# A change to a kernel

A Trainium2 kernel in raw Bass. Each change is traced through the code before it is run; then its result is given, and at the end why.

## The inputs

The reference program's inputs, by name, type and shape:

~~~text
x: float32 [16, 128, 256]
ctx_1024: float32 [16, 128, 256]
mask_1x1xSxS2_if1: int32 [1, 1, 128, 128]
mask_BxSxS2_fk0: float32 [16, 128, 128]
g_xattn: float32 [2]
g_ffn: float32 [2]
L0_xattn_Wq: float32 [256, 256]
L0_xattn_bq: float32 [256]
L0_xattn_Wk: float32 [256, 256]
L0_xattn_bk: float32 [256]
L0_xattn_Wv: float32 [256, 256]
L0_xattn_bv: float32 [256]
L0_xattn_Wo: float32 [256, 256]
L0_xattn_bo: float32 [256]
L0_ffn_Wg: float32 [8, 256, 256]
L0_ffn_Wu: float32 [8, 256, 256]
L0_ffn_Wd: float32 [8, 256, 256]
L0_ffn_Wr: float32 [256, 8]
L0_ffn_temperature: float32 [1]
L1_xattn_Wq: float32 [256, 256]
L1_xattn_bq: float32 [256]
L1_xattn_Wk: float32 [256, 256]
L1_xattn_bk: float32 [256]
L1_xattn_Wv: float32 [256, 256]
L1_xattn_bv: float32 [256]
L1_ffn_wg: float32 [256, 8]
L1_ffn_w1: float32 [8, 256, 1024]
L1_ffn_w2: float32 [8, 1024, 256]
~~~

## The kernel

This version passes the check below. Parts that the changes do not touch are left out, as marked.

~~~python
import math
from contextlib import ExitStack
import numpy as np
import concourse.bass as bass
from concourse import mybir
ALU = mybir.AluOpType
ACT = mybir.ActivationFunctionType
AX = mybir.AxisListType
F32 = mybir.dt.float32
F32R = mybir.dt.float32r
BF16 = mybir.dt.bfloat16
I32 = mybir.dt.int32
P = 128
B, S, D = 16, 128, 256
K2 = D // P
H, DH = 16, 16
T = B * S
GB = 4
G = B // GB
GT = GB * S
UNITS = 2 * B
# ... lines 22 to 26 left out
NH = B // 2
STEPS = B + 5
F1 = 1024
CAP = T // E
# ... lines 31 to 56 left out
        self.sem, self.per = sem, per
    def credit(self, eng):
        eng.sem_inc(self.sem, self.per)
    def now(self, g, n):
        return g * self.per + (self.per + n)
# ... lines 62 to 65 left out
class Steps(Signal):
    def __init__(self, sem, per):
        super().__init__(sem, per)
        self.last = 0
    def done(self, ins):
        ins.then_inc(self.sem, 1)
        self.last += 1
        return self.last
def block_kernel(nc, x, ctxT, maskf, mask0, gx, gf, wa0, bcols, bv0, bo0, w0, wrs, temp, wa1, bv1,
                 w1, w2, const, out, slots, kept):
    with ExitStack() as ctx:
        def sem(name):
            return ctx.enter_context(nc.semaphore(name))
        def sb(name, cols, dt=F32):
            return ctx.enter_context(nc.sbuf_tensor(name, [P, cols], dt))
        psum = ctx.enter_context(nc.psum_tensor("psum", [P, 8, 512], F32))
        ps = psum
        MX, ST, TL, GA, UP, DN = 0, 2, 4, 5, 6, 7
        x_all = sb("x_all", B * ROW).rearrange("p (t c) -> p t c", c=ROW)
# ... lines 85 to 136 left out
        w4 = [[w.rearrange("p (a n) -> p a n", a=2) for w in pair(2 * 2048)] for _ in range(2)]
        diT = [[w.rearrange("p (k c) -> p k c", k=K2) for w in pair(K2 * CAP)] for _ in range(2)]
        h4 = [[w.rearrange("p (f c) -> p f c", f=8) for w in pair(8 * CAP)] for _ in range(2)]
# ... lines 140 to 194 left out
        tok_idx = sb("tok_idx", B, I32)
# ... lines 196 to 199 left out
        raw4 = [fcut(4096).rearrange("p (a n) -> p a n", a=2) for _ in range(2)]
        xd = [fcut(D) for _ in range(2)]
        yo = [[fcut(D) for j in range(2)] for i in range(2)]
# ... lines 203 to 213 left out
        def alone(eng):
            eng.sem_inc(s_passed, 1)
# ... lines 216 to 254 left out
        s_disp = sem("rows_dispatched")
        c3_hi, c3_lo = signal("ctx3_high", 1), signal("ctx3_low", 1)
        na, nat = signal("xn2_ready", GB), signal("xn2_transposed", GB)
        na_hi, na_lo = signal("xn2T_high", 2), signal("xn2T_low", 2)
        nb, nbt = signal("xn3_ready", GB), signal("xn3_transposed", GB)
        nb_hi, nb_lo = signal("xn3T_high", 2), signal("xn3T_low", 2)
        pk3, pv3, pq3 = signal("k1_projected", 2), signal("v1_projected", 2), signal("q1_projected", 2)
        k1_ok, v1_ok, q1_ok = signal("k1_ready", 2), signal("v1_ready", 2), signal("q1_ready", 2)
        s1 = signal("scores1_ready", 1)
        s1m, m1 = signal("scores1_masked", 1), signal("max1_ready", 1)
        e1 = signal("probs1_ready", GB)
        t1 = signal("probs1_transposed", 1)
        p1_ok = signal("probs1T_ready", 1)
        a1 = signal("attn1_ready", 2)
        x3 = signal("x3_ready", GB)
        l1, l1c, l1t = signal("logits1_ready", 1), signal("logits1_copied", 1), signal("logits1_transposed", 1)
        ex1, r1e = signal("gate_shift_ready", 1), signal("gate_exp_ready", 1)
        oh1, loc1 = signal("onehot_ready", 1), signal("places_ready", 1)
# ... lines 273 to 279 stand in the diff
        xd_t = signal("slots_transposed", 2)
        di_hi, di_lo = signal("slotsT_high", 2), signal("slotsT_low", 2)
        h1, h1_hi, h1_lo = signal("hidden_ready", 16), signal("hidden_high", 16), signal("hidden_low", 16)
        d4 = signal("expert1_out_ready", 2)
        y4 = signal("rows_out_ready", 2)
# ... lines 285 to 290 stand in the diff
            return t[:, :, 2 * c * P:(2 * c + 2) * P].rearrange("p k (b t) -> p b k t", b=2)
        def slot_cols(t):
            return t.rearrange("p k (b t) -> p b k t", b=2)
        def in_bank(i):
            return ps[:, i, :].rearrange("p (b k t) -> p b k t", b=2, k=K2)
        def halves(i):
            return ps[:, i, :].rearrange("p (m t) -> p m t", m=2)
        def front(i):
            return ps[:, i, 0:2 * P].rearrange("p (k t) -> p k t", k=K2)
        def x1_bank(b):
            return DN if b < GB - 1 else TL
        def experts_of(b):
            return 2 * (b - GB) - 1, 2 * (b - GB)
        def routed_at(b):
            return b // GB - 1 if b % GB == 0 and 0 < b // GB <= G else None
        def norm_at(b):
# ... lines 307 to 316 left out
        def _(sp):
# ... lines 318 to 338 left out
            for i, b in enumerate((bv0, bo0, bv1)):
# ... lines 340 to 347 left out
            x_load(2, 4, B)
# ... lines 349 to 367 left out
            def ctx_load(g):
                sp.wait_ge(c3_lo.sem, c3_lo.before(g, 1))
                alone(sp)
                sp.wait_ge(c3_hi.sem, c3_hi.before(g, 1))
                alone(sp)
                sp.dma_start(c_in, ctxT[:, bass.ds(g * GT, GT)].rearrange("(k p) t -> p k t", p=P)).then_inc(s_c3, 16)
            def mask_load(g):
                sp.wait_ge(s1m.sem, s1m.before(g, 1))
                alone(sp)
                sp.dma_start(mask, maskf[bass.ds(g * GB, GB)].rearrange("b q k -> q b k")).then_inc(s_m3, 16)
            def base_out(g):
                sp.wait_ge(x3.sem, x3.now(g, GB))
                alone(sp)
                sp.dma_start(out[bass.ds(g * GB, GB)].rearrange("b s d -> s b d"), x_all[:, bass.ds(g * GB, GB), 0:D]
                             ).then_inc(s_base, 16)
            def load4(i, e):
                sp.dma_start(raw4[i][:, 0, :].rearrange("p (k n) -> p k n", k=K2),
                             w1[e].rearrange("e (k p) n -> p (e k) n", p=P)).then_inc(s_raw4[i], 16)
                sp.dma_start(raw4[i][:, 1, :].rearrange("p (f n) -> p f n", f=8),
                             w2[e].rearrange("e (f p) n -> p (e f) n", p=P)).then_inc(s_raw4[i], 16)
            for b in range(STEPS):
                h = (b + 1) // 2 + 1
                if b == STEPS - 3:
                    sp.wait_ge(pv, B)
# ... lines 392 to 398 left out
                    if 0 <= n < E:
                        keep(n)
                    if E <= n + 2 < NF:
                        gate_up_load(n + 2)
                    if E <= n + 1 < NF:
                        down_load(n + 1)
            sp.wait_ge(hl, 2 * NF)
            mask_load(0)
            with sp.Fori(0, G - 1) as g:
                ctx_load(g + 1)
                mask_load(g + 1)
                base_out(g)
            sp.wait_ge(c3_lo.sem, c3_lo.total(G))
            sp.wait_ge(s1m.sem, s1m.total(G))
            load4(0, slice(0, 1))
            base_out(G - 1)
# ... lines 415 to 424 stand in the diff
                    sp.wait_ge(w4_hi.sem, w4_hi.now(g, 2 * i + 2))
                    alone(sp)
                    sp.wait_ge(w4_l1.sem, w4_l1.now(g, i + 1))
                    alone(sp)
                    sp.wait_ge(w4_l2.sem, w4_l2.now(g, i + 1))
                    alone(sp)
                    load4(i, bass.ds(2 * g + 2 + i, 1))
        @block.scalar
        def _(act):
            for s in (c3_hi,):
                s.credit(act)
            def ctx_high(h):
                act.wait_ge(s_c[h % 2], 16 * (h // 2) + 16)
                if h >= 2:
                    act.wait_ge(pj_k, 2 * (h - 2) + 2)
                    act.wait_ge(pj_v, h - 1)
                act.activation(cH[h % 2][0], c_half[h % 2], ACT.Copy).then_inc(c_hi, 1)
            def xn_high(h, bank):
# ... lines 443 to 445 left out
                act.activation(slot_cols(xH[h % 2][0]), in_bank(bank), ACT.Copy).then_inc(xt_hi, 1)
            def k_high(h, bank):
                act.wait_ge(pj_k, 2 * h + 2)
                for m in range(2):
# ... lines 450 to 452 left out
                    act.activation(kT[h % 2][0][:, m, :], halves(bank)[:, m, :], ACT.Identity, bias=biasc[:, 2 + m:3 + m]
                                   ).then_inc(k_hi, 1)
            def q_high(h, bank):
                act.wait_ge(pj_q, 2 * h + 2)
                for m in range(2):
                    if h >= 2:
                        act.wait_ge(sc_q, 4 * (h - 1))
                    act.activation(qT[h % 2][:, m, :], halves(bank)[:, m, :], ACT.Identity, bias=biasc[:, m:m + 1]
# ... lines 461 to 553 left out
            for b in range(GB, STEPS):
# ... lines 555 to 559 left out
                if b <= B:
# ... lines 561 to 563 left out
                if b < B:
# ... lines 565 to 569 left out
                if b <= B:
# ... lines 571 to 578 left out
                if b < B:
# ... lines 580 to 584 left out
                if b <= B and group is None:
# ... lines 586 to 599 left out
                if runs(fb):
                    h_high(fb, 1)
                if group is not None:
                    sigmoid_exp(group)
            for s in (w4_hi, na_hi, nb_hi, k1_ok, q1_ok, e1, p1_ok, l1c, r1e):
                s.credit(act)
            def split(g, i, a):
                act.wait_ge(s_raw4[i], 32 * g + 32)
                if not isinstance(g, int) or (g, i) != (0, 0):
                    act.wait_ge(d4.sem, d4.before(g, i + 1))
                act.activation(w4[i][0][:, a, :], raw4[i][:, a, :], ACT.Copy).then_inc(w4_hi.sem, 1)
            def turn3(ga, gb, gn):
                if gb is not None:
                    act.wait_ge(t1.sem, t1.now(gb, 1))
                    act.wait_ge(a1.sem, a1.before(gb, 2))
                    act.activation(p1T, ps[:, 4, :].rearrange("p (b q) -> p b q", b=GB), ACT.Copy).then_inc(p1_ok.sem, 1)
# ... lines 616 to 621 stand in the diff
                        act.wait_ge(pq3.sem, pq3.before(ga, 2))
                        act.activation(two_seqs(xnT[0], c), in_bank(2 + c), ACT.Copy).then_inc(na_hi.sem, 1)
                    for m in range(2):
                        act.wait_ge(pk3.sem, pk3.now(ga, m + 1))
                        act.wait_ge(s1.sem, s1.before(ga, 1))
                        act.activation(k1[:, m, :], ps[:, m, :], ACT.Identity, bias=biasc[:, 6 + m:7 + m]).then_inc(k1_ok.sem, 1)
                    for m in range(2):
                        act.wait_ge(pq3.sem, pq3.now(ga, m + 1))
                        act.activation(q1[:, m, :], ps[:, m, :], ACT.Identity, bias=bq1s[:, m:m + 1], scale=1.0 / 16
                                       ).then_inc(q1_ok.sem, 1)
                if gb is not None:
                    for c in range(2):
                        act.wait_ge(nbt.sem, nbt.now(gb, 2 * c + 2))
                        act.wait_ge(l1.sem, l1.before(gb, 1))
                        act.activation(two_seqs(xnT_b[0], c), in_bank(6 + c), ACT.Copy).then_inc(nb_hi.sem, 1)
                if gn is not None:
# ... lines 638 to 642 left out
                if ga is not None:
                    act.wait_ge(m1.sem, m1.now(ga, 1))
                    act.wait_ge(x3.sem, x3.before(ga, GB))
# ... lines 646 to 660 left out
                act.wait_ge(h1.sem, h1.before(g, 8 * i + 8))
                act.activation(slot_cols(diT[i][0]), in_bank(6 + i), ACT.Copy).then_inc(di_hi.sem, 1)
            def hidden(g, i, f):
                if f == 0:
                    act.wait_ge(d4.sem, d4.before(g, i + 1))
                act.wait_ge(h1.sem, h1.now(g, 8 * i + f + 1))
                act.activation(h4[i][0][:, f, :], ps[:, f % 4, 0:CAP], ACT.Relu).then_inc(h1_hi.sem, 1)
            def turn(g, last):
                for i in range(2):
                    nxt = (g, 1) if i == 0 else (g + 1, 0)
                    more = i == 0 or not last
                    for f in range(8):
                        hidden(g, i, f)
                        if more and f == 1:
                            split(*nxt, 0)
# ... lines 676 to 682 stand in the diff
            turn(E // 2 - 1, True)
        @block.vector
        def _(dve):
            su = s_setup
            for s in (na, dsa):
                s.credit(dve)
            def step(ins):
                dve.wait_ge(vs.sem, vs.done(ins))
            def weights_low(n):
                m = ORDER0[n]
                dve.wait_ge(s_wa_hi, n + 1)
                dve.tensor_tensor(wa[1][:, m, :, :], wa0_raw[:, m, :, :], wa[0][:, m, :, :], ALU.subtract).then_inc(s_wa_lo, 1)
            def constants_ready():
                dve.wait_ge(s_const, 16)
                su.done(dve.tensor_copy(parity[:, 1:2], cst[:, C_ODD:C_ODD + 1]))
                su.done(dve.tensor_scalar(parity[:, 0:1], cst[:, C_ODD:C_ODD + 1], -1.0, 1.0, ALU.mult, ALU.add))
                su.done(dve.tensor_scalar(neg_ident[:, :], ident, -1.0, None, ALU.mult))
                su.done(dve.tensor_copy(ident_b[:, :], ident))
            def masks_ready():
                dve.wait_ge(s_mask0, 16)
                su.done(dve.tensor_scalar(hide, mask0_raw, 0.0, HIDDEN, ALU.is_equal, ALU.mult))
                su.done(dve.tensor_scalar(ones_r[:, :], ident, 0.0, 1.0, ALU.mult, ALU.add))
                su.done(dve.memset(ones_b[:, :], 1.0))
                su.done(dve.tensor_copy(tri_b[:, :], cst[:, C_TRI:C_TRI + P]))
            def values_ready():
                for p in range(2):
                    su.done(dve.memset(v0[p][:, :, :, DH + 1:32], 0.0))
                    su.done(dve.memset(v0[p][:, :, :, DH:DH + 1], 1.0))
# ... lines 711 to 713 left out
            def fill_ready():
                su.done(dve.memset(fill[:, 0:ROW - 1], 0.0))
                dve.memset(fill[:, ROW - 1:ROW], float(2 * T)).then_inc(s_fill, 1)
            def small_ready():
                for i in range(2):
                    su.done(dve.memset(wr[i].bitcast(F32), 0.0))
                dve.wait_ge(su.sem, su.last)
                su.done(dve.tensor_copy(wr[0][:, :, :, 0:E], wr_raw))
                su.done(dve.memset(ones_before[:, :], 0.0))
                su.done(dve.tensor_copy(tokn[:, :], cst[:, C_TOK:C_TOK + 2 * GB]))
                su.done(dve.tensor_scalar(bq1s[:, :], biasc[:, 4:6], 1.0 / 16, None, ALU.mult))
                su.done(dve.reciprocal(scal[:, 5:6], scal[:, 4:5]))
                dve.wait_ge(su.sem, su.last)
                dve.tensor_tensor(wr[1][:, :, :, 0:E], wr_raw, wr[0][:, :, :, 0:E], ALU.subtract).then_inc(s_wr, 1)
# ... lines 728 to 732 left out
            def normalise(b, n, dst, done):
                dve.tensor_scalar(dst, x_all[:, b, 0:D], mv[:, n, 0:1], rstd[:, n:n + 1], ALU.subtract, ALU.mult
                                  ).then_inc(done, 1)
            def moments0(h):
                dve.wait_ge(s_x[min(h, 2)], 16)
                for i in range(2):
                    vs.done(dve.bn_stats(stats[:, i, :], x_all[:, 2 * h + i, 0:D]))
                dve.wait_ge(vs.sem, vs.last)
                for i in range(2):
                    vs.done(dve.bn_aggr(mv[:, i, :], stats[:, i, :]))
                dve.wait_ge(vs.sem, vs.last)
# ... lines 744 to 754 left out
            def xn_low(h, bank):
                dve.wait_ge(xt_hi, h + 1)
                dve.tensor_tensor(slot_cols(xH[h % 2][1]), in_bank(bank), slot_cols(xH[h % 2][0]), ALU.subtract).then_inc(xt_lo, 1)
            def k_low(h, bank):
                dve.wait_ge(k_hi, 2 * h + 2)
                for m in range(2):
                    dve.scalar_tensor_tensor(kT[h % 2][1][:, m, :], halves(bank)[:, m, :], biasc[:, 2 + m:3 + m],
                                             kT[h % 2][0][:, m, :], ALU.add, ALU.subtract).then_inc(k_lo, 1)
            def v_add(h, bank):
                dve.wait_ge(pj_v, h + 1)
                dve.tensor_tensor(v0[h % 2][:, :, :, 0:DH], ps[:, bank, :].rearrange("p (b h d) -> p b h d", b=2, d=DH),
                                  bv0r.rearrange("p (o h d) -> p o h d", o=1, d=DH).to_broadcast([P, 2, H, DH]), ALU.add
                                  ).then_inc(v_ok, 1)
            def q_low(h, bank):
                dve.wait_ge(q_hi, 2 * h + 2)
                for m in range(2):
                    if h:
                        dve.wait_ge(q_m, 4 * (h - 1) + 2 * m + 2)
                    dve.scalar_tensor_tensor(qL[:, m, :], halves(bank)[:, m, :], biasc[:, m:m + 1], qT[h % 2][:, m, :],
                                             ALU.add, ALU.subtract).then_inc(q_lo, 1)
# ... lines 775 to 794 left out
            def o_low(b):
                dve.wait_ge(oT_hi, b + 1)
                dve.tensor_tensor(oT[1], front(TL), oT[0], ALU.subtract).then_inc(oT_lo, 1)
# ... lines 798 to 820 left out
            def x1_low(b):
                dve.wait_ge(x1_hi, b + 1)
                sel = slice(b % GB * P, (b % GB + 1) * P)
                dve.tensor_tensor(xnF[b // GB % 2][1][:, :, sel], front(x1_bank(b)), xnF[b // GB % 2][0][:, :, sel],
                                  ALU.subtract).then_inc(x1_lo, 1)
# ... lines 826 to 830 left out
            def h_low(n, m):
                i = 2 * n + m
                dve.wait_ge(hh, i + 1)
                dve.tensor_tensor(hT[n % 2][1][:, m, :], gu[i % 2], hT[n % 2][0][:, m, :], ALU.subtract).then_inc(hl, 1)
            def accumulate(n, half):
# ... lines 836 to 841 left out
                for j in range(2):
                    t = 2 * half + j
                    ins = dve.scalar_tensor_tensor(x_all[:, g * GB + t, 0:D], ps[:, DN, j * D:(j + 1) * D],
                                                   w_exp[g % 2][:, t, e:e + 1], x_all[:, g * GB + t, 0:D], ALU.mult, ALU.add)
                    if j:
                        ins.then_inc(ac, 1)
                    else:
                        vs.done(ins)
# ... lines 850 to 853 left out
            def seq(ins):
                dve.wait_ge(re_step.sem, re_step.done(ins))
# ... lines 856 to 900 left out
            def x_norm3(g):
                dsa.last = 0
                if isinstance(g, int):
                    dve.wait_ge(ac, 2 * E)
                    dve.wait_ge(x1t, B)
# ... lines 906 to 910 left out
            def moments3(steps, g, half):
                for b in range(GB):
                    alone(dve)
                    steps.done(dve.bn_stats(st3[:, half * GB + b, :], x_of(g, b)))
                dve.wait_ge(steps.sem, steps.now(g, steps.last))
                for b in range(GB):
                    alone(dve)
                    steps.done(dve.bn_aggr(mv3[:, half * GB + b, :], st3[:, half * GB + b, :]))
                dve.wait_ge(steps.sem, steps.now(g, steps.last))
            def root3(steps, g, half):
                sel = slice(half * GB, (half + 1) * GB)
                reciprocal_root(dve, lambda ins: dve.wait_ge(steps.sem, steps.now(g, steps.done(ins))),
                                mv3[:, sel, 1:2].rearrange("p n o -> p (n o)"), rstd3[:, sel], newton3[:, sel])
            def normalise3(g, b, half, xn3, turned, sig):
# ... lines 925 to 927 left out
                dve.tensor_scalar(xn3[b], x_of(g, b), mv3[:, n, 0:1], rstd3[:, n:n + 1], ALU.subtract, ALU.mult
# ... lines 929 to 940 left out
            dve.wait_ge(su.sem, su.last)
# ... lines 942 to 977 left out
            for b in range(GB, STEPS):
# ... lines 979 to 981 left out
                if b < B:
# ... lines 983 to 985 left out
                if b <= B:
# ... lines 987 to 991 left out
                if b <= B:
# ... lines 993 to 1004 left out
                if b <= B:
# ... lines 1006 to 1008 left out
                if b <= B:
# ... lines 1010 to 1015 left out
                if b + 1 < B:
                    maximum(2 * b + 2)
                if group is not None or b % 2 and b <= B:
# ... lines 1019 to 1025 left out
                if b <= B and group is None and b % 2 == 0:
# ... lines 1027 to 1038 left out
                    else:
                        q_low(nxt, TL)
                if runs(fb):
                    h_mult(fb, 1)
                if group is not None:
                    routing_z(group)
                if ahead:
                    if b % 2:
                        xn_low(nxt, TL)
                    else:
                        v_add(nxt, TL)
                if runs(fb):
                    h_low(fb, 1)
                if group is not None:
                    distance(group)
                if runs(fb - 1):
# ... lines 1055 to 1060 stand in the diff
                def seqb(ins):
                    dve.wait_ge(dsb.sem, dsb.now(gb, dsb.done(ins)))
                if gb is not None:
                    dve.wait_ge(e1.sem, e1.now(gb, GB))
                    seqb(dve.reciprocal(gsc, sum1))
                    seqb(dve.tensor_scalar(gsc, gsc, tgate[:, 1:2], None, ALU.mult))
                if ga is not None:
                    for c in range(2):
                        dve.wait_ge(na_hi.sem, na_hi.now(ga, c + 1))
                        dve.tensor_tensor(two_seqs(xnT[1], c), in_bank(2 + c), two_seqs(xnT[0], c), ALU.subtract
                                          ).then_inc(na_lo.sem, 1)
                if gb is not None:
                    for b in range(GB):
                        dve.wait_ge(a1.sem, a1.now(gb, b // 2 + 1))
                        dve.scalar_tensor_tensor(x_of(gb, b), ps[:, 6 + b // 2, (b % 2) * D:(b % 2 + 1) * D], gsc[:, b:b + 1],
                                                 x_of(gb, b), ALU.mult, ALU.add).then_inc(x3.sem, 1)
                    dve.wait_ge(x3.sem, x3.now(gb, GB))
                    moments3(dsb, gb, 1)
                    root3(dsb, gb, 1)
                    for b in range(GB):
                        normalise3(gb, b, 1, xn_b, nbt, nb)
                if ga is not None:
                    for c in range(2):
                        dve.wait_ge(pv3.sem, pv3.now(ga, c + 1))
                        dve.wait_ge(a1.sem, a1.before(ga, 2))
                        dve.tensor_tensor(v1[:, 2 * c:2 * c + 2, :], ps[:, 2 + c, :].rearrange("p (b n) -> p b n", b=2),
                                          bv1r.rearrange("p (o n) -> p o n", o=1).to_broadcast([P, 2, D]), ALU.add
                                          ).then_inc(v1_ok.sem, 1)
                if gb is not None:
                    seqb(dve.tensor_copy(x_all[:, bass.ds(gb * GB, GB), D:D + 1], rstd3[:, GB:2 * GB].rearrange("p (b o) -> p b o", o=1)))
                    seqb(dve.scalar_tensor_tensor(x_all[:, bass.ds(gb * GB, GB), D + 1:D + 2], mv3[:, GB:2 * GB, 0:1], -1.0,
                                                  rstd3[:, GB:2 * GB].rearrange("p (b o) -> p b o", o=1), ALU.mult, ALU.mult))
                    seqb(dve.tensor_copy(x_all[:, bass.ds(gb * GB, GB), D + 3:D + 4], tokn[:, 0:GB].rearrange("p (b o) -> p b o", o=1)))
                    for c in range(2):
# ... lines 1095 to 1100 stand in the diff
                    dve.wait_ge(t1.sem, t1.before(ga, 1))
                    dve.scalar_tensor_tensor(sc1, mask, NEG, ps[:, 4, :].rearrange("p (b k) -> p b k", b=GB), ALU.mult, ALU.add
                                             ).then_inc(s1m.sem, 1)
                    dve.wait_ge(s1m.sem, s1m.now(ga, 1))
                    dve.wait_ge(e1.sem, e1.before(ga, GB))
                    dve.tensor_reduce(nmax, sc1, AX.X, ALU.max).then_inc(dsm.sem, 1)
                    dve.wait_ge(dsm.sem, dsm.now(ga, 1))
                    dve.tensor_scalar(nmax, nmax, -1.0, None, ALU.mult).then_inc(m1.sem, 1)
                lp = ps[:, 5, 0:GB * E].rearrange("p (b e) -> p b e", e=E)
                top, rank, gate, row, place, own = (r3s[i] for i in range(6))
                def over8(col):
                    return col.rearrange("p (t o) -> p t o", o=1).to_broadcast([P, GB, E])
                def pick_expert():
                    dve.wait_ge(l1t.sem, l1t.now(gb, 1))
                    seqb(dve.tensor_reduce(top, lp, AX.X, ALU.max))
                    seqb(dve.tensor_tensor(r3[0], lp, over8(top), ALU.is_equal))
# ... lines 1117 to 1119 left out
                    dve.tensor_tensor(r3[2], lp, over8(top), ALU.subtract).then_inc(ex1.sem, 1)
                    dve.wait_ge(ex1.sem, ex1.now(gb, 1))
                    dve.tensor_tensor(oh_b[:, :, :], r3[0], over8(rank), ALU.is_equal).then_inc(oh1.sem, 1)
                def pick_place():
# ... lines 1124 to 1126 left out
                    seqb(dve.scalar_tensor_tensor(row, rank, -float(CAP), own, ALU.mult, ALU.add))
# ... lines 1128 to 1135 left out
                    seqb(dve.tensor_tensor(row, row, place, ALU.add))
                    seqb(dve.scalar_tensor_tensor(row, place, float(CAP), row, ALU.is_lt, ALU.mult))
                    dve.tensor_tensor(tok_idx[:, bass.ds(gb * GB, GB)], row, tokn[:, GB:2 * GB], ALU.add).then_inc(dest.sem, 1)
                    dve.wait_ge(dest.sem, dest.now(gb, 1))
                    seqb(dve.tensor_tensor(ones_before[:, :], ones_before[:, :], counted[:, :], ALU.add))
                    seqb(dve.tensor_scalar(tokn[:, :], tokn[:, :], float(GT), None, ALU.add))
                if ga is not None:
                    mask_and_max()
                if gn is not None:
                    x_norm3(gn)
                if gb is not None:
                    pick_expert()
                    pick_place()
                assert dsb.last in (0, DSB), dsb.last
            turn3(0, None, 1)
            with dve.Fori(0, G - 2) as g:
                turn3(g + 1, g, g + 2)
            turn3(G - 1, G - 2, None)
# ... lines 1154 to 1159 stand in the diff
                        else xs[:, 4 * g + 2 * i + j, :]
                    dve.wait_ge(xd_t.sem, xd_t.now(g, 1) if i else xd_t.before(g, 2))
                    dve.tensor_scalar(xd[j], row[:, 0:D], row[:, D:D + 1], row[:, D + 1:D + 2], ALU.mult, ALU.add
                                      ).then_inc(xd_ok.sem, 1)
            def slots_low(g, i):
                dve.wait_ge(di_hi.sem, di_hi.now(g, i + 1))
                dve.tensor_tensor(slot_cols(diT[i][1]), in_bank(6 + i), slot_cols(diT[i][0]), ALU.subtract
                                  ).then_inc(di_lo.sem, 1)
            def split_w2(g, i):
                dve.wait_ge(w4_hi.sem, w4_hi.now(g, 2 * i + 2))
                dve.tensor_tensor(w4[i][1][:, 1, :], raw4[i][:, 1, :], w4[i][0][:, 1, :], ALU.subtract).then_inc(w4_l2.sem, 1)
            def hidden_low(g, i, f):
# ... lines 1172 to 1186 stand in the diff
                for i in range(2):
# ... lines 1188 to 1203 stand in the diff
            with dve.Fori(0, E // 2 - 1) as g:
                turn(g, False)
            turn(E // 2 - 1, True)
        @block.tensor
        def _(pe):
            for s in (nat, pv3):
                s.credit(pe)
            THREE = ((0, 0), (0, 1), (1, 0))
            def product(dst, left, right, last_of=None):
                n = 0
                for k in range(K2):
                    for i, j in THREE:
                        mm = pe.matmul(dst, left(i, k), right(j, k), start=(n == 0), stop=(n == 3 * K2 - 1))
                        n += 1
                return mm
            def k_project(h, bank):
                pe.wait_ge(c_hi, h + 1)
                pe.wait_ge(c_lo, h + 1)
                for m in range(2):
                    product(ps[:, bank, m * HT:(m + 1) * HT], lambda i, k: wa[i][:, 1, k, m * P:(m + 1) * P],
                            lambda j, k: cH[h % 2][j][:, k, :]).then_inc(pj_k, 1)
            def v_project(h, bank):
                pe.wait_ge(c_lo, h + 1)
                for s in range(2):
                    mm = product(ps[:, bank, s * D:(s + 1) * D], lambda i, k: cH[h % 2][i][:, k, s * P:(s + 1) * P],
                                 lambda j, k: wa[j][:, 2, k, :])
                mm.then_inc(pj_v, 1)
            def xn_transpose(h, bank):
                pe.wait_ge(ln0, 2 * h + 2)
                for s in range(2):
                    for k in range(K2):
                        mm = pe.transpose(ps[:, bank, s * 256 + k * P:s * 256 + (k + 1) * P], xn0[s][:, k * P:(k + 1) * P], ident)
                mm.then_inc(xt_tr, 1)
            def q_project(h, bank):
                pe.wait_ge(xt_lo, h + 1)
                for m in range(2):
                    product(ps[:, bank, m * HT:(m + 1) * HT], lambda i, k: wa[i][:, 0, k, m * P:(m + 1) * P],
# ... lines 1241 to 1255 left out
            def scores_for_max(u):
# ... lines 1257 to 1261 left out
                for m in range(2):
                    for j in range(2):
                        r = 32 * (2 * gp + j)
                        mm = pe.matmul(ps[:, MX + j, m * 256:(m + 1) * 256], qT[h % 2][r:r + 32, m, t:t + P],
                                       kM[h % 2][r:r + 32, m, :, t:t + P], start=False, stop=True, skip_group_check=True)
                mm.then_inc(sc_q, 1)
# ... lines 1268 to 1280 left out
            def shift(u):
                pe.wait_ge(dg, u + 1)
                for j in range(2):
                    mm = pe.matmul(ps[:, ST + j, :], ones_r[:, :], diag[:, 4 * j:4 * j + 4, :],
                                   start=False, stop=True, skip_group_check=True)
                mm.then_inc(sc_k, 1)
# ... lines 1287 to 1294 left out
            def values(b):
# ... lines 1296 to 1306 left out
                for gp in range(2):
                    for j in range(2):
                        c = 2 * gp + j
                        for s in range(4):
                            head = (s // 2) * 8 + c * 2 + s % 2
                            mm = pe.matmul(ps[32 * s:32 * s + 32, TL, c * P:(c + 1) * P], v0[h % 2][:, b % 2, head, :],
                                           probs[gp][:, 4 * j + s, :], start=True, stop=True, skip_group_check=True)
                mm.then_inc(pv, 1)
            def o_transpose(b):
                pe.wait_ge(o_raw, b + 1)
                for c in range(4):
                    mm = pe.transpose(ps[:, TL, c * P:(c + 1) * P], oT_raw[:, c, :], ident)
                mm.then_inc(o_tr, 1)
            def o_back(b):
                pe.wait_ge(o_n, b + 1)
                for k in range(K2):
                    mm = pe.transpose(ps[:, TL, k * P:(k + 1) * P], o_tok[:, k * P:(k + 1) * P], ident)
                mm.then_inc(o_nt, 1)
# ... lines 1325 to 1327 left out
            def x1_transpose(b):
# ... lines 1329 to 1331 left out
                for k in range(K2):
                    mm = pe.transpose(ps[:, x1_bank(b), k * P:(k + 1) * P], xn1[:, k * P:(k + 1) * P], ident)
                mm.then_inc(x1t, 1)
# ... lines 1335 to 1351 left out
            def down(n, half):
# ... lines 1353 to 1360 left out
                for j in range(2):
                    t = 2 * half + j
                    mm = product(ps[:, DN, j * D:(j + 1) * D], lambda a, k: hT[n % 2][a][:, k, t * P:(t + 1) * P],
                                 lambda c, k: w2s[n % 2][c][:, GU + k * D:GU + (k + 1) * D])
                mm.then_inc(dn, 1)
# ... lines 1366 to 1368 left out
            def logits0_transpose(g):
                pe.wait_ge(lgc, g + 1)
                for t in range(GB):
                    mm = pe.transpose(ps[:, MX + 1, t * E:(t + 1) * E], lgT[0:E, t * P:(t + 1) * P], ident[0:E, 0:E])
                mm.then_inc(lgt, 1)
# ... lines 1374 to 1387 left out
            def first_piece(b, bank):
                h = (b + 1) // 2 + 1
                if b % 2:
                    k_project(h, bank)
                else:
                    q_project(h, bank)
            def second_piece(b, bank):
                h = (b + 1) // 2 + 1
                if b % 2:
                    xn_transpose(h, bank)
                else:
                    v_project(h, bank)
# ... lines 1400 to 1422 left out
            for b in range(GB, STEPS):
                fa, fb = experts_of(b)
                nxt = (b + 1) // 2 + 1
                if 1 <= b <= B:
                    values(b - 1)
                if b < B:
# ... lines 1429 to 1431 left out
                if 1 <= b <= B:
# ... lines 1433 to 1435 left out
                if 1 <= b <= B:
# ... lines 1437 to 1442 left out
                if 1 <= b <= B:
# ... lines 1444 to 1446 left out
                if b < B:
# ... lines 1448 to 1465 left out
                elif b <= B:
# ... lines 1467 to 1492 left out
            pe.wait_ge(x1_lo, B)
            pe.wait_ge(r_z, G)
            pe.wait_ge(s_wa1_lo, 1)
            def turn3(ga, gb):
                def transposes3(g, b, xn3, bank, sig, done):
                    pe.wait_ge(sig.sem, sig.now(g, b + 1))
                    for k in range(K2):
                        mm = pe.transpose(ps[:, bank + b // 2, (b % 2) * 256 + k * P:(b % 2) * 256 + (k + 1) * P],
                                          xn3[b][:, k * P:(k + 1) * P], ident)
                    mm.then_inc(done.sem, 1)
                if gb is not None:
                    for b in range(GB):
                        pe.wait_ge(e1.sem, e1.now(gb, b + 1))
                        mm = pe.transpose(ps[:, 4, b * P:(b + 1) * P], sc1[:, b, :], ident)
                    mm.then_inc(t1.sem, 1)
                def k1_project():
                    pe.wait_ge(c3_hi.sem, c3_hi.now(ga, 1))
                    pe.wait_ge(c3_lo.sem, c3_lo.now(ga, 1))
                    pe.wait_ge(q1_ok.sem, q1_ok.before(ga, 2))
# ... lines 1512 to 1516 left out
                if ga is not None:
                    pe.wait_ge(v1_ok.sem, v1_ok.before(ga, 2))
                    for b in range(GB):
                        transposes3(ga, b, xn_a, 2, na, nat)
                if gb is not None:
# ... lines 1522 to 1525 left out
                    for b in range(GB):
                        mm = pe.matmul(ps[:, 6 + b // 2, (b % 2) * D:(b % 2 + 1) * D], p1T[:, b, :], v1[:, b, :], start=True, stop=True)
                        if b % 2:
                            mm.then_inc(a1.sem, 1)
                if ga is not None:
                    if gb is not None:
                        k1_project()
                    pe.wait_ge(na_hi.sem, na_hi.now(ga, 2))
                    pe.wait_ge(na_lo.sem, na_lo.now(ga, 2))
                    for c in range(2):
                        for i in range(2):
                            b = 2 * c + i
                            mm = product(ps[:, 2 + c, i * D:(i + 1) * D], lambda i, k: cT[i][:, k, b * P:(b + 1) * P],
                                         lambda j, k: wa[j][:, 2, k, :])
                        mm.then_inc(pv3.sem, 1)
                    pe.wait_ge(k1_ok.sem, k1_ok.now(ga, 2))
# ... lines 1542 to 1547 left out
                if ga is not None:
                    pe.wait_ge(q1_ok.sem, q1_ok.now(ga, 2))
                    if gb is None:
                        pe.wait_ge(ac, 2 * NF)
                    else:
                        pe.wait_ge(p1_ok.sem, p1_ok.before(ga, 1))
                    for b in range(GB):
                        for k in range(2):
                            mm = pe.matmul(ps[:, 4, b * P:(b + 1) * P], q1[:, k, b * P:(b + 1) * P], k1[:, k, b * P:(b + 1) * P],
                                           start=(k == 0), stop=(k == 1))
                    mm.then_inc(s1.sem, 1)
# ... lines 1559 to 1563 left out
                if gb is not None:
                    pe.wait_ge(l1c.sem, l1c.now(gb, 1))
                    alone(pe)
                    for b in range(GB):
                        mm = pe.transpose(ps[:, 5, b * E:(b + 1) * E], lg1T[0:E, b * P:(b + 1) * P], ident[0:E, 0:E])
                    mm.then_inc(l1t.sem, 1)
# ... lines 1570 to 1582 left out
            for s in (xd_t, h1, d4):
                s.credit(pe)
            def slots_transposed(g, i):
                pe.wait_ge(xd_ok.sem, xd_ok.now(g, 2 * i + 2))
                pe.wait_ge(di_lo.sem, di_lo.before(g, i + 1))
                for j in range(2):
                    for k in range(K2):
                        mm = pe.transpose(ps[:, 6 + i, j * 256 + k * P:j * 256 + (k + 1) * P], xd[j][:, k * P:(k + 1) * P], ident)
                mm.then_inc(xd_t.sem, 1)
            def hidden(g, i, f):
                n = 8 * i + f
                if f == 0:
                    pe.wait_ge(di_hi.sem, di_hi.now(g, i + 1))
                    pe.wait_ge(di_lo.sem, di_lo.now(g, i + 1))
                    pe.wait_ge(w4_hi.sem, w4_hi.now(g, 2 * i + 1))
                    pe.wait_ge(w4_l1.sem, w4_l1.now(g, i + 1))
# ... lines 1599 to 1615 stand in the diff
                    for f in range(8):
# ... lines 1617 to 1623 stand in the diff
            turn(E // 2 - 1, True)
        @block.gpsimd
        def _(pool):
            for s in (c3_lo, w4_l1, out_left):
                s.credit(pool)
            def ctx0_low(h):
                pool.wait_ge(c_hi, h + 1)
                pool.tensor_tensor(cH[h % 2][1], c_half[h % 2], cH[h % 2][0], ALU.subtract).then_inc(c_lo, 1)
            def k_masks(h):
                for m in range(2):
                    pool.wait_ge(k_hi, 2 * h + m + 1)
                    if h >= 2:
                        pool.wait_ge(sc_q, 4 * (h - 1))
                    pool.tensor_tensor(kM[h % 2][:, m, :, :], kT[h % 2][0][:, m:m + 1, :].to_broadcast([P, 2, HT]),
                                       parity[:, :].rearrange("p (r o) -> p r o", o=1).to_broadcast([P, 2, HT]), ALU.mult
                                       ).then_inc(k_m, 1)
# ... lines 1640 to 1646 left out
            def gate_up_split(n):
# ... lines 1648 to 1654 left out
                pool.tensor_tensor(w2s[i][1][:, 0:GU], raw[i][:, 0:GU], w2s[i][0][:, 0:GU], ALU.subtract).then_inc(gu_lo, 1)
            def down_split(n):
# ... lines 1657 to 1661 left out
                pool.tensor_tensor(w2s[i][1][:, GU:W2C], raw[i][:, GU:W2C], w2s[i][0][:, GU:W2C], ALU.subtract
# ... lines 1663 to 1673 left out
            for b in range(STEPS):
                fa, fb = experts_of(b)
                nxt = (b + 1) // 2 + 1
                if b < B:
# ... lines 1678 to 1684 left out
                if 0 < b < B:
                    x_with_bias(b)
                if b + 1 < B:
# ... lines 1688 to 1691 left out
                if b == 2:
                    pool.wait_ge(s_fill, 1)
                    pool.dma_start(slots[0:T, :].rearrange("(t p) c -> p t c", p=P),
                                   fill[:, :].rearrange("p (o c) -> p o c", o=1).to_broadcast([P, T // P, ROW])
                                   ).then_inc(s_disp, 16)
# ... lines 1697 to 1706 left out
            pool.wait_ge(wo, B)
            pool.tensor_copy(wa[0][:, 0:3, :, :], wa1_raw).then_inc(s_wa1_hi, 1)
            pool.wait_ge(s_wa1_hi, 1)
            pool.tensor_tensor(wa[1][:, 0:3, :, :], wa1_raw, wa[0][:, 0:3, :, :], ALU.subtract).then_inc(s_wa1_lo, 1)
            def split_w1(g, i):
                pool.wait_ge(w4_hi.sem, w4_hi.now(g, 2 * i + 1))
                pool.tensor_tensor(w4[i][1][:, 0, :], raw4[i][:, 0, :], w4[i][0][:, 0, :], ALU.subtract).then_inc(w4_l1.sem, 1)
            def ctx_low(g):
                pool.wait_ge(c3_hi.sem, c3_hi.now(g, 1))
                pool.tensor_tensor(cT[1], c_in, cT[0], ALU.subtract).then_inc(c3_lo.sem, 1)
            def dispatch(g):
                pool.wait_ge(dest.sem, dest.now(g, 1))
                for t in range(g * GB, g * GB + GB):
                    pool.indirect_dma_start(out=slots[:, :], out_offset=bass.IndirectOffsetOnAxis(ap=tok_idx[:, t:t + 1], axis=0),
                                            in_=x_all[:, t, :], in_offset=None).then_inc(s_disp, 16)
            ctx_low(0)
            pool.wait_ge(s_disp, 16)
            for g in range(1, G):
                ctx_low(g)
# ... lines 1726 to 1739 stand in the diff
                                            ).then_inc(s_sc[i], 16)
            def rows_have_left(g, i):
                pool.wait_ge(s_sc[i], 32 * g + 32)
                alone(pool)
                pool.sem_inc(out_left.sem, 1)
            def turn(g, last):
                for i in range(2):
                    scatter(g, i)
                    if not last:
                        split_w1(g + 1, i)
                    rows_have_left(g, i)
            split_w1(0, 1)
            with pool.Fori(0, E // 2 - 1) as g:
                turn(g, False)
            turn(E // 2 - 1, True)
            for i in range(2):
                pool.wait_ge(s_sc[i], 32 * (E // 2))
def layout(inputs):
    a = {k: np.asarray(v) for k, v in inputs.items()}
    mask0 = a["mask_1x1xSxS2_if1"][0, 0]
    rows = np.arange(D).reshape(2, 4, 2, DH).transpose(1, 0, 2, 3).reshape(-1)
    return {
# ... lines 1762 to 1764 left out
        "wa0": np.stack([a["L0_xattn_Wq"].T, a["L0_xattn_Wk"].T, a["L0_xattn_Wv"].T, a["L0_xattn_Wo"].T[rows]]),
# ... lines 1766 to 1774 left out
def kernel(**inputs):
# ... lines 1776 to 1783 left out
    out = nc.dram_tensor("out", (B, S, D), F32, kind="ExternalOutput").ap()
# ... lines 1785 to 1789 left out
~~~

## The check

Each version is built for the chip and then run in the instruction-level simulator with its race detector on. The run must end, and the outputs must be finite and agree with the reference within bounds. A version can fail by a data race, a semaphore race, a deadlock, NaN or inf, wrong values, a read of memory that it has not written, or a refusal by the build. The simulator fills memory that was never written with NaN and refuses most reads of bytes that still belong to an earlier tile.

## Change 1, to the kernel above

~~~diff
--- before.py
+++ after.py
@@ -273,7 +273,7 @@
         dest = signal("rows_ready", 1)
         dsa, dsb = Steps(sem("vector_step3a"), DSA), Steps(sem("vector_step3b"), DSB)
         dsm = Steps(sem("vector_max_step3"), 1)
-        s_xs = [sem("first_slots_loaded"), sem("other_slots_loaded")]
+        s_xs = [sem(f"{n}_slots_loaded") for n in ("first", "second", "other")]
         s_raw4 = [sem(f"expert1_weights_loaded{i}") for i in range(2)]
         w4_hi, w4_l1, w4_l2 = signal("expert1_high", 4), signal("expert1_w1_low", 2), signal("expert1_w2_low", 2)
         xd_ok = signal("slots_normalised", 4)
@@ -285,6 +285,7 @@
         idx4 = signal("row_numbers_ready", 2)
         out_left = signal("rows_out_left", 2)
         s_sc = [sem(f"rows_scattered{i}") for i in range(2)]
+        d4_first = sem("last_out_first_tile_ready")
         ds4 = Steps(sem("vector_step4"), 2)
         block = ctx.enter_context(nc.Block())
         def two_seqs(t, c):
@@ -415,10 +416,10 @@
             sp.wait_ge(s_disp, 16 * B + 16)
             sp.wait_ge(s_base, 16 * G)
             sp.wait_ge(dsb.sem, dsb.total(G))
-            for n, tiles in enumerate((slice(0, 4), slice(4, B))):
+            for n, tiles in enumerate((slice(0, 2), slice(2, 4), slice(4, B))):
                 sp.dma_start(xs[:, tiles, :], slots[tiles.start * P:tiles.stop * P, :].rearrange("(t p) c -> p t c", p=P)
                              ).then_inc(s_xs[n], 16)
-                if n == 0:
+                if n == 1:
                     load4(1, slice(1, 2))
             with sp.Fori(0, E // 2 - 1) as g:
                 for i in range(2):
@@ -616,6 +617,7 @@
                     if ga is None:
                         act.wait_ge(a1.sem, a1.total(G))
                         split(0, 0, 0)
+                        split(0, 0, 1)
                 if ga is not None:
                     for c in range(2):
                         act.wait_ge(nat.sem, nat.now(ga, 2 * c + 2))
@@ -676,7 +678,6 @@
                     if more:
                         slots_high(*nxt)
                         split(*nxt, 1)
-            split(0, 0, 1)
             slots_high(0, 0)
             with act.Fori(0, E // 2 - 1) as g:
                 turn(g, False)
@@ -1055,6 +1056,9 @@
                     accumulate(fb - 1, 1)
             for s in (nb, na_lo, nb_lo, v1_ok, s1m, m1, x3, ex1, oh1, dest, dsm, dsb):
                 s.credit(dve)
+            def first_split(a, done):
+                dve.wait_ge(w4_hi.sem, w4_hi.now(0, a + 1))
+                dve.tensor_tensor(w4[0][1][:, a, :], raw4[0][:, a, :], w4[0][0][:, a, :], ALU.subtract).then_inc(done, 1)
             dve.wait_ge(ac, 2 * NF)
             def turn3(ga, gb, gn):
                 dsb.last = 0
@@ -1095,6 +1099,8 @@
                         dve.wait_ge(nb_hi.sem, nb_hi.now(gb, c + 1))
                         dve.tensor_tensor(two_seqs(xnT_b[1], c), in_bank(6 + c), two_seqs(xnT_b[0], c), ALU.subtract
                                           ).then_inc(nb_lo.sem, 1)
+                    if ga is None:
+                        first_split(0, w4_l1.sem)
                 def mask_and_max():
                     dve.wait_ge(s1.sem, s1.now(ga, 1))
                     dve.wait_ge(s_m3, 16 * ga + 16)
@@ -1154,6 +1160,8 @@
             turn3(None, G - 1, None)
             for s in (xd_ok, di_lo, w4_l2, h1_lo, y4, ds4, idx4):
                 s.credit(dve)
+            dve.wait_ge(s_disp, 16 * B + 16)
+            first_split(1, w4_l2.sem)
             def slots_norm(g, i):
                 for j in range(2):
                     row = xs[:, bass.ds(4 * g + 2 * i + j, 1), :].rearrange("p a c -> p (a c)") if not isinstance(g, int) \
@@ -1172,15 +1180,20 @@
                 dve.wait_ge(h1_hi.sem, h1_hi.now(g, 8 * i + f + 1))
                 dve.scalar_tensor_tensor(h4[i][1][:, f, :], ps[:, f % 4, 0:CAP], 0.0, h4[i][0][:, f, :], ALU.max, ALU.subtract
                                          ).then_inc(h1_lo.sem, 1)
-            def rows_out(g, i):
-                dve.wait_ge(d4.sem, d4.now(g, i + 1))
+            def rows_out(g, i, last):
+                if last:
+                    dve.wait_ge(d4_first, 1)
+                else:
+                    dve.wait_ge(d4.sem, d4.now(g, i + 1))
                 dve.wait_ge(out_left.sem, out_left.before(g, i + 1))
                 t = 4 * g + 2 * i
                 sel = slice(t, t + 2) if isinstance(g, int) else bass.ds(t, 2)
                 dve.tensor_copy(out_idx[i][:, :].rearrange("p (a o) -> p a o", o=1), xs[:, sel, D + 3:D + 4]).then_inc(idx4.sem, 1)
                 for j in range(2):
+                    if last and j:
+                        dve.wait_ge(d4.sem, d4.now(g, i + 1))
                     row = xs[:, t + j, :] if isinstance(g, int) else xs[:, bass.ds(t + j, 1), :].rearrange("p a c -> p (a c)")
-                    ins = dve.scalar_tensor_tensor(yo[i][j], ps[:, 4 + i, j * D:(j + 1) * D], row[:, D + 2:D + 3],
+                    ins = dve.scalar_tensor_tensor(yo[i][j], ps[:, 4 if last and j else 4 + i, j * D:(j + 1) * D], row[:, D + 2:D + 3],
                                                    row[:, 0:D], ALU.mult, ALU.add)
                     ins.then_inc(y4.sem if j else ds4.sem, 1)
             def turn(g, last):
@@ -1188,16 +1201,14 @@
                     nxt = (g, 1) if i == 0 else (g + 1, 0)
                     more = i == 0 or not last
                     if more:
-                        if i == 1:
-                            dve.wait_ge(s_xs[1], 16)
+                        dve.wait_ge(s_xs[1 + i], 16)
                         slots_norm(*nxt)
                     for f in range(8):
                         hidden_low(g, i, f)
                     if more:
                         slots_low(*nxt)
                         split_w2(*nxt)
-                    rows_out(g, i)
-            split_w2(0, 0)
+                    rows_out(g, i, last and i == 1)
             dve.wait_ge(s_xs[0], 16)
             slots_norm(0, 0)
             slots_low(0, 0)
@@ -1599,17 +1610,22 @@
                 pe.wait_ge(h1_lo.sem, h1_lo.now(g, n - 3) if n >= 4 else h1_lo.before(g, 16 - 3 + n))
                 product(ps[:, f % 4, 0:CAP], lambda a, k: w4[i][a][:, 0, k * F1 + f * P:k * F1 + (f + 1) * P],
                         lambda b, k: diT[i][b][:, k, :]).then_inc(h1.sem, 1)
-            def down4(g, i):
+            def down4(g, i, last):
                 pe.wait_ge(w4_hi.sem, w4_hi.now(g, 2 * i + 2))
                 pe.wait_ge(w4_l2.sem, w4_l2.now(g, i + 1))
                 pe.wait_ge(y4.sem, y4.before(g, i + 1))
+                if last:
+                    pe.wait_ge(y4.sem, y4.now(g, 1))
                 for j in range(2):
+                    bank = 4 if last and j else 4 + i
                     for f in range(8):
                         if j == 0:
                             pe.wait_ge(h1_lo.sem, h1_lo.now(g, 8 * i + f + 1))
                         for n, (a, b) in enumerate(THREE):
-                            mm = pe.matmul(ps[:, 4 + i, j * D:(j + 1) * D], h4[i][a][:, f, j * P:(j + 1) * P],
+                            mm = pe.matmul(ps[:, bank, j * D:(j + 1) * D], h4[i][a][:, f, j * P:(j + 1) * P],
                                            w4[i][b][:, 1, f * D:(f + 1) * D], start=(f == 0 and n == 0), stop=(f == 7 and n == 2))
+                    if last and j == 0:
+                        mm.then_inc(d4_first, 1)
                 mm.then_inc(d4.sem, 1)
             def turn(g, last):
                 for i in range(2):
@@ -1617,7 +1633,7 @@
                         hidden(g, i, f)
                     if i == 0 or not last:
                         slots_transposed(*((g, 1) if i == 0 else (g + 1, 0)))
-                    down4(g, i)
+                    down4(g, i, last and i == 1)
             slots_transposed(0, 0)
             with pe.Fori(0, E // 2 - 1) as g:
                 turn(g, False)
@@ -1726,14 +1742,13 @@
                 if g >= 2:
                     dispatch(g - 2)
             dispatch(G - 2)
-            split_w1(0, 0)
             dispatch(G - 1)
             def scatter(g, i):
-                pool.wait_ge(y4.sem, y4.now(g, i + 1))
-                pool.wait_ge(ds4.sem, ds4.now(g, i + 1))
                 pool.wait_ge(idx4.sem, idx4.now(g, i + 1))
                 alone(pool)
-                for j in range(2):
+                for j, rows in enumerate((ds4, y4)):
+                    pool.wait_ge(rows.sem, rows.now(g, i + 1))
+                    alone(pool)
                     pool.indirect_dma_start(out=out.rearrange("b s d -> (b s) d"),
                                             out_offset=bass.IndirectOffsetOnAxis(ap=out_idx[i][:, j:j + 1], axis=0),
                                             in_=yo[i][j], in_offset=None, bounds_check=T - 1, oob_is_err=False
~~~

### Trace

1. Hunks in order.
- `s_xs` grows to three semaphores; `d4_first` is new.
- SP: the `xs` load becomes tiles 0:2, 2:4, 4:16; `load4(1, …)` follows `n == 1`.
- ACT: `split(0, 0, 1)` moves into the last `turn3`; it writes `w4[0][0][:, 1, :]`, increments `w4_hi`.
- DVE: `first_split(0, w4_l1.sem)` in the last `turn3`; `first_split(1, w4_l2.sem)` after a wait on `s_disp`; `split_w2(0, 0)` goes.
- DVE `rows_out`: last unit waits `d4_first`, reads j=1 from bank 4; `s_xs[1 + i]` waits.
- PE `down4`: last unit writes j=0 to bank 5, j=1 to bank 4.
- Pool: `split_w1(0, 0)` goes; `scatter` waits per row tile.

2. Constants. `xs` holds B = 16 tiles, indexed `4 * g + 2 * i + j`, so E // 2 = 4 turns, E = 8, CAP = 256, G = 4. `now(g, n) = g*per + per + n`; `credit` adds `per` once. `before` is left out; `xd_t.before(g, 2)` for i = 0 reads as g*per + n.

3. `xs` loads. `s_xs[0]` covers tiles 0–1, read by `slots_norm(0, 0)`. Turn g=0, i=0 waits `s_xs[1]` before `slots_norm(0, 1)`, tiles 2–3. i=1 waits `s_xs[2]` before tiles 4–5. At g=3, i=0 reads tiles 14–15, loaded under `s_xs[2]`, waited on in earlier turns. Each semaphore has one DMA of 16, so each wait has one meaning.

4. ACT move. `w4_hi.credit(act)` stands before `split` is defined, so values run 4, 5, 6 on one engine, as before. `split` waits `s_raw4[0] >= 32`, both loads of `load4(0, …)`, issued after `c3_lo.total(G)` and `s1m.total(G)`, both met by the end of `turn3(G - 1, G - 2)`. Does ACT block DVE? `split` needs only SP and `a1.total(G)`; `nb_hi` follows it on ACT. No cycle. Could `w4[0][0][:, 1, :]` overlay a live buffer? The `pair` allocation is left out. `split(0, 0, 0)` already wrote the other half here, and this point lies after `a1.total(G)`; the printed lines show no other user.

5. `first_split(0, w4_l1.sem)`. DVE waits `w4_hi >= 4 + 1 = 5`, writes `w4[0][1][:, 0, :]`, increments `w4_l1`. Operands are SBUF, starting on partition 0, legal on DVE. `w4_l1` now has increments from two engines. Pool credits it by 2 in its first instructions: `for s in (c3_lo, w4_l1, out_left): s.credit(pool)`. DVE's increment comes after waits that chain through `c3_lo` increments on Pool, so the value is 2 then 3.

6. Is `w4_l1.now(0, 1) = 3` met by one increment only? PE `hidden(0, 0, 0)` waits `w4_l1 >= 3`. Candidates: DVE `first_split(0)` and Pool `split_w1(0, 1)`. Pool's waits `w4_hi.now(0, 3) = 7`, ACT's `split(0, 1, 0)`, issued after `hidden(0, 0, 1)`, which waits `h1.now(0, 2)`, incremented by PE after passing that very wait. So Pool's increment follows the wait. Independently, Pool's `dispatch(G - 1)` waits `dest.now(3, 1)`, produced by DVE after `first_split(0)`. The count is unambiguous: 3 from DVE, 4 from Pool. SP's `w4_l1.now(0, 1)` and `now(0, 2) = 4` keep their meaning.

7. Does the earlier write of `w4[0][1][:, 0, :]` collide with anything? Formerly Pool wrote it after `dispatch(G - 2)` was issued and `w4_hi >= 5`; Pool's `dispatch(G - 2)` waited only `dest.now(2, 1)`, DVE's own earlier work. DVE now also sits after `x3.now(3, 4)` and `nb_hi.now(3, 2)`. Dispatch DMAs were not awaited by the old writer either, only issued. Whether `w4` aliases a dispatch source or descriptor operand is in omitted lines; the printed sources are `x_all` and `tok_idx`, separate `sb` tensors. Nothing printed conflicts.

8. `first_split(1, w4_l2.sem)`. It follows `w4_l2.credit(dve)`, giving 2 then 3 = `now(0, 1)`. It waits `w4_hi >= 6`, the same value as `split_w2(0, 0)`. The added `dve.wait_ge(s_disp, 16 * B + 16)` = 272 is the full total: one fill plus 16 dispatches. SP waits the same value. Dispatch needs `dest`, already done on DVE, so it cannot hang. The removed `split_w2(0, 0)` carried no other wait.

9. Removed `split_w1(0, 0)` carried `w4_hi >= 5` on Pool. `dispatch(G - 1)` does not touch `w4` or `raw4`; the later `split_w1(0, 1)` waits 7 itself. SP's reload of `raw4[0]` still waits `w4_hi.now(0, 2)`, `w4_l1 >= 3`, `w4_l2 >= 3`, covering all readers.

10. Last unit on PE, g=3, i=1. j=0 writes bank 5 columns 0:256; j=1 writes bank 4 columns 256:512. Bank 5 was last read by `rows_out(2, 1)`, covered by `y4.before(3, 2) = 8`. Bank 4 was last read by `rows_out(3, 0)`; the new `y4.now(3, 1) = 9` covers it. The j=0 read there increments `ds4`, not `y4`, but both are DVE instructions and the passing kernel's bank reuse rests on `y4` following it on that queue; the PSUM page of the Trainium skill calls the VectorE queue strict FIFO. Could the wait hang? `rows_out(3, 0)` needs `d4.now(3, 1)`, done earlier on PE, and `out_left.before(3, 1)`, which needs scatter (2, 0). It precedes `hidden_low(3, 1, ·)` on DVE. It completes.

11. Increments. `d4_first` sits on the last j=0 matmul, `d4.sem` on the last j=1 matmul: different instructions, one increment each. The last turn is outside `Fori`, so `d4_first` rises once to 1. Each group begins with `start=True`, in its own bank.

12. Last unit on DVE. After `d4_first >= 1` it reads bank 5 columns 0:256 while PE writes bank 4: different banks. Before j=1, `dve.wait_ge(d4.sem, d4.now(g, i + 1))` = 10 orders the bank 4 read, columns 256:512, matching the write. ACT touches only banks 0–3 and 6–7 here. `yo[1][j]` and `out_idx[1]` reuse stays under `out_left.before(3, 2)`.

13. `scatter`. j=0 waits `idx4` and `ds4.now(g, i + 1)`; j=1 waits `y4`. DMA j reads `yo[i][j]` and `out_idx[i][:, j]`, each covered. `ds4` is a `Steps`, inheriting `now`; credit 2, one increment per unit. The two DMAs write distinct rows as before; `s_sc[i]` counts 32 per turn, unchanged.

14. Weighing. No printed line gives an unordered access, an ambiguous wait or a cycle. The riskiest new accesses are PE's write to bank 4 in the last unit, closed by `pe.wait_ge(y4.sem, y4.now(g, 1))`, and the two-engine `w4_l1`, closed by the `w4_hi >= 7` chain through PE. The remaining doubt is buffer overlay for the earlier `w4` writes, in omitted lines. The forecast is a pass.

Verdict before the run: it passes the check (chance of passing: 77 in 100).

### Result

The version passed the check. It also gave the right result on a Trainium2 chip.

## Why change 1 passed

A near version failed with a data race:

~~~text
PsumBankConflict: PSUM bank conflict (core 0): DVE READ(psum) and the earlier PE WRITE(psum) both use PSUM bank 5, partitions 0-31, and nothing orders them: the earlier instruction is PE instruction #4257 and engine DVE is only synchronized with PE instructions through #4236.
Prior Instruction I-9230 :  PE Matmult out=[dt.float32@psum_set+2816:[[4096, 128], [1, 256]]] in=[dt.float32r@arena_set+11776:[[33792, 128], [1, 256]], dt.float32r@arena_set+26240:[[33792, 128], [1, 128]]] start_tensor_calc=False stop_tensor_calc=False tile_size=(128, 128) tile_position=(0, 0) 
[cut]
~~~

From that version to this one:

~~~diff
--- before.py
+++ after.py
@@ -1194,5 +1194,5 @@
                         dve.wait_ge(d4.sem, d4.now(g, i + 1))
                     row = xs[:, t + j, :] if isinstance(g, int) else xs[:, bass.ds(t + j, 1), :].rearrange("p a c -> p (a c)")
-                    ins = dve.scalar_tensor_tensor(yo[i][j], ps[:, 4 + i, j * D:(j + 1) * D], row[:, D + 2:D + 3],
+                    ins = dve.scalar_tensor_tensor(yo[i][j], ps[:, 4 if last and j else 4 + i, j * D:(j + 1) * D], row[:, D + 2:D + 3],
                                                    row[:, 0:D], ALU.mult, ALU.add)
                     ins.then_inc(y4.sem if j else ds4.sem, 1)
@@ -1615,10 +1615,13 @@
                 pe.wait_ge(w4_l2.sem, w4_l2.now(g, i + 1))
                 pe.wait_ge(y4.sem, y4.before(g, i + 1))
+                if last:
+                    pe.wait_ge(y4.sem, y4.now(g, 1))
                 for j in range(2):
+                    bank = 4 if last and j else 4 + i
                     for f in range(8):
                         if j == 0:
                             pe.wait_ge(h1_lo.sem, h1_lo.now(g, 8 * i + f + 1))
                         for n, (a, b) in enumerate(THREE):
-                            mm = pe.matmul(ps[:, 4 + i, j * D:(j + 1) * D], h4[i][a][:, f, j * P:(j + 1) * P],
+                            mm = pe.matmul(ps[:, bank, j * D:(j + 1) * D], h4[i][a][:, f, j * P:(j + 1) * P],
                                            w4[i][b][:, 1, f * D:(f + 1) * D], start=(f == 0 and n == 0), stop=(f == 7 and n == 2))
                     if last and j == 0:
~~~

The weak spot is the last `down4`, where DVE starts reading on `d4_first`, before the j=1 matmuls finish.

In the near version both halves used `ps[:, 4 + i, …]`, bank 5 for i = 1. After `dve.wait_ge(d4_first, 1)` DVE was ordered only after the j=0 group (#4236). The message names PE #4257, whose output offset 2816 = 5 × 512 + 256 is the j=1 half of bank 5. It lies 21 instructions later, within the 24 matmuls of that group. The message is cut before it names the DVE reader; the printed code leaves only the j=0 `scalar_tensor_tensor` on columns 0:256, since the j=1 read waits `d4.now(g, i + 1)` first.

The rule comes from the message and from the Trainium skill, "PSUM — Partial Sum Buffer": two engines on one bank and quadrant collide even at disjoint columns. The original kernel was protected by `d4.now(g, i + 1)`, which waits for both halves.

`bank = 4 if last and j else 4 + i` sends j=1 to bank 4, and DVE's read index matches. Reusing bank 4 is ordered by `pe.wait_ge(y4.sem, y4.now(g, 1))`, which is met after `rows_out(3, 0)` reads it. No run without only that wait is shown. No chip run of the near version is shown; the skill page gives `PSUM_COLLISION` and wrong reads for such overlap.

The trace in hindsight. Steps 10 and 12 decided it: j=1 moved to bank 4, so the read after `d4_first` meets no PE write in bank 5. 

Several values rested on left-out lines: `before` was inferred as g*per + n (8 for `y4.before(3, 2)`), and E = 8 was inferred from the `xs` indexing. Steps 4 and 7 left the `pair` overlay of `w4` open; the pass under the race detector and the right chip result show no conflict in those runs. Step 10 covered the j=0 read of bank 4 by queue order. Step 14 ranked bank 4 reuse and the two-engine `w4_l1` as the riskiest; the near version failed on bank 5, the check of step 12.

To carry over. When a consumer is released after part of a matmul output, check that the remaining matmuls write another PSUM bank or quadrant, or wait for that consumer's read, since unordered accesses to other columns of the same bank and quadrant still collide. Then check that the borrowed bank's last reader is waited for.
